# A change to a kernel

A Trainium2 kernel in raw Bass. Each change is traced through the code before it is run; then its result is given, and at the end why.

## The inputs

From the reference program:

~~~python
kernel_name = 'mk_flamingo_gated_d1_seqx_r4_16dc65'
~~~

The reference program's inputs, by name, type and shape:

~~~text
x: float32 [8, 256, 512]
ctx_2048: float32 [8, 256, 512]
mask_SxS2_bc0: bool [256, 256]
mask_BxS2_bk0: bool [8, 256]
g_xattn: float32 [1]
g_ffn: float32 [1]
L0_xattn_Wq: float32 [512, 512]
L0_xattn_bq: float32 [512]
L0_xattn_Wk: float32 [128, 512]
L0_xattn_bk: float32 [128]
L0_xattn_Wv: float32 [128, 512]
L0_xattn_bv: float32 [128]
L0_xattn_Wo: float32 [512, 512]
L0_xattn_bo: float32 [512]
L0_ffn_gate_w: float32 [512, 1536]
L0_ffn_up_w: float32 [512, 1536]
L0_ffn_down_w: float32 [1536, 512]
L0_ffn_gate_scale: float32 [1536]
L0_ffn_up_scale: float32 [1536]
L0_ffn_down_scale: float32 [512]
~~~

## The kernel

This version passes the check below. Parts that the changes do not touch are left out, as marked.

~~~python
import concourse.bass as bass
from concourse import mybir
from contextlib import ExitStack
NB, L, D = 8, 256, 512
H, G, HD = 32, 8, 16
HPG = H // G
F = 1536
P = 128
TT = L // P
KT = D // P
FT = F // P
PAIRS = H // 2
KV = G * HD
SX = 4.0
SWQK = 16.0
SWVO = 256.0
SQK = SX * SWQK
SSC = SQK * SQK * 4.0
SM = 2048.0
SA = 64.0
SF = 64.0
BIG = 1.0e30
STEPS = 32
SUMS_AT = 2
WHEN = {
    ("load_c", 0): -62, ("cT", 0): -60, ("cT", 1): -58, ("k", 0): -56, ("put_k", 0): -55, ("get_k", 0): -31,
    ("load_x", 0): -62, ("stats1", 0): -60, ("power", 0): -59, ("shift1", 0): -59, ("norm1", 0): -51,
    ("xT", 0): -50, ("xT", 1): -44, ("q", 0): -38, ("q", 1): -36, ("put_q", 0): -34, ("get_q", 0): -31,
    ("v", 0): -30, ("pad_row", 0): -30, ("padc", 0): -2,
    ("mrow", 0): -5, ("rows", 0): -4, ("mrow", 1): 11, ("rows", 1): 12,
    ("gather", 0): 19, ("den", 0): 35, ("gather", 1): 35, ("recip", 0): 39, ("load_xb", 0): 18, ("add_bo", 0): 21,
    ("spread", 0): 42, ("split_att", 0): 43, ("spread", 1): 44, ("split_att", 1): 45,
    ("out", 0): 48, ("out", 1): 50, ("power", 1): 51, ("shift2", 0): 51, ("norm2", 0): 53,
    ("x2T", 0): 54, ("x2T", 1): 56,
    **{("gu", c): 59 + 2 * c for c in range(FT)}, **{("fuse", c): 60 + 2 * c for c in range(FT)},
    **{("fsplit", c): 62 + 2 * c for c in range(FT)},
    ("down_a", 0): 83, ("down_b", 0): 85, ("down_a", 1): 87, ("down_b", 1): 89,
    ("add_y", 0): 86, ("store", 0): 87, ("add_y", 1): 90, ("store", 1): 91,
}
ROWS_AT = ((WHEN["mrow", 1] - SUMS_AT) // 4, (WHEN["mrow", 0] + STEPS - SUMS_AT) // 4)
CHAINS = {
    "a": [("cT", 0), ("cT", 1), ("k", 0), ("xT", 0), ("xT", 1), ("q", 0), ("q", 1), ("v", 0)],
    "b": [("spread", 0), ("spread", 1), ("out", 0), ("out", 1), ("x2T", 0), ("x2T", 1)],
    "c": [("gu", c) for c in range(FT)] + [("down", 0), ("down", 1)],
}
A_USES, B_USES, C_USES = (len(chain) for chain in CHAINS.values())
A_HIGH = A_USES - 1
A_PLACE = {piece: n + 1 for n, piece in enumerate(CHAINS["a"])}
BANK = {
    **{piece: 0 for chain in "ab" for piece in CHAINS[chain]},
    **{piece: 1 + n % 2 for n, piece in enumerate(CHAINS["c"])},
}
SETUP = ["Wk", "columns", "Wq0", "Wq1", "Wq2", "Wq3", "Wv", "mask", "Wo0", "Wo1", "Wo2", "Wo3"]
SETUP_AT = {0: (0, 2), 5: (2, 6), 22: (6, 8), 28: (8, 12)}
GATES_AT = 24
RING = 4
def bank_waits(piece, b):
    when = {**WHEN, ("down", 0): WHEN["down_a", 0], ("down", 1): WHEN["down_a", 1]}
    lines, counts = list(when), {}
    for name, chain in CHAINS.items():
        last = []
# ... lines 62 to 71 left out
def past(eng, sem, count):
    if not isinstance(count, int) or count > 0:
        eng.wait_ge(sem, count)
def place(j):
    at = L * (2 * (j % 2) + j // 2)
    return slice(at, at + L)
def there(r, off):
    return not isinstance(r, int) or 0 <= r + off < NB
def xattn_ffn(nc, x, ctx, mask_qk, mask_pad, g_att, g_ffn, Wq, bq, Wk, bk, Wv, bv, Wo, bo,
              gate_w, up_w, down_w, gate_s, up_s, down_s, ident_in, spread_in, out):
    f32, f16, f8, u8 = mybir.dt.float32, mybir.dt.float16, mybir.dt.float8e4, mybir.dt.uint8
    ALU, ACT, AX = mybir.AluOpType, mybir.ActivationFunctionType, mybir.AxisListType
    es = ExitStack()
    with es:
        def sb(name, shape, dt):
            return es.enter_context(nc.sbuf_tensor(name, shape, dt))
        def sem(name):
            return es.enter_context(nc.semaphore(name))
        wq_h, wq_l = sb("wq_h", [P, KT, D], f16), sb("wq_l", [P, KT, D], f16)
# ... lines 91 to 94 left out
        ident, spread = sb("ident", [P, P], f32), sb("spread", [2 * H, KT, P], f16)
# ... lines 96 to 109 left out
        xin, xn = sb("xin", [P, TT, D], f32), sb("xn", [P, TT, D], f32)
        cin = sb("cin", [P, TT, D], f32)
        xh, xl = sb("xh", [P, KT, L], f16), sb("xl", [P, KT, L], f16)
        ch, cl = sb("ch", [P, KT, L], f16), sb("cl", [P, KT, L], f16)
        qh, ql = sb("qh", [P, KT, L], f16), sb("ql", [P, KT, L], f16)
        kh, kl = sb("kh", [P, L], f16), sb("kl", [P, L], f16)
        qs = [sb(f"qs{i}", [P, PAIRS, L], f16) for i in range(2)]
        ks = [sb(f"ks{i}", [P, G, L], f16) for i in range(2)]
        va = [sb(f"va{i}", [P, TT, G, 32], f32) for i in range(2)]
        mq = [sb(f"mq{i}", [P, TT, L], f32) for i in range(2)]
        padrow = sb("padrow", [P, L], f32)
        padc = [sb(f"padc{i}", [P, TT], f32) for i in range(2)]
        mx, junk = sb("mx", [P, TT, H], f32), sb("junk", [P, 2 * HPG, L], mybir.dt.bfloat16)
        nm_h, nm_l = sb("nm_h", [H // 2, L], f16), sb("nm_l", [H // 2, L], f16)
        ws = sb("ws", [P, 4, HPG, L], f32)
        un = sb("un", [P, G, L], f32)
        att_u, att, den, rden = sb("att_u", [P, KT, L], f32), sb("att", [P, KT, L], f32), sb("den", [H, L], f32), sb("rden", [H, L], f32)
        rd = sb("rd", [2 * H, L], f16)
        at_h, at_l = sb("at_h", [P, KT, L], f16), sb("at_l", [P, KT, L], f16)
        xb, x2n = sb("xb", [P, TT, D], f32), sb("x2n", [P, TT, D], f32)
        x2 = [sb(f"x2_{i}", [P, TT, D], f32) for i in range(2)]
        h2_h, h2_l = sb("h2_h", [P, KT, L], f16), sb("h2_l", [P, KT, L], f16)
        th, ga = sb("th", [P, RING, L], f32), sb("ga", [P, RING, L], f32)
# ... lines 133 to 145 left out
        sc = [es.enter_context(nc.psum_tensor(f"sc{i}", [P, 2 * D], f32)) for i in range(2)]
        av = es.enter_context(nc.psum_tensor("av", [P, D], f32))
        work = [es.enter_context(nc.psum_tensor(f"work{i}", [P, D], f32)) for i in range(3)]
        q_dram = nc.dram_tensor("q_scratch", [2, D, L], f16, kind="Internal").ap()
        k_dram = nc.dram_tensor("k_scratch", [2, KV, L], f16, kind="Internal").ap()
# ... lines 151 to 154 left out
        ld_x, ld_c, ld_xb = sem("ld_x"), sem("ld_c"), sem("ld_xb")
# ... lines 156 to 159 left out
        a_ready, a_high, a_free = sem("a_ready"), sem("a_high"), sem("a_free")
        b_ready, b_free = sem("b_ready"), sem("b_free")
        c_ready, c_free = sem("c_ready"), sem("c_free")
        stats = [sem("stats1"), sem("stats2")]
# ... lines 164 to 166 left out
        shift = [sem("shift1"), sem("shift2")]
        normed = [sem("normed1"), sem("normed2")]
# ... lines 169 to 171 left out
        exp_done, av_ready, un_ready = sem("exp_done"), sem("av_ready"), sem("un_ready")
        mr_ready, mr_high, mr_free, mr_in = sem("mr_ready"), sem("mr_high"), sem("mr_free"), sem("mr_in")
# ... lines 174 to 183 left out
        x_v = x.rearrange("b (t p) f -> b p t f", p=P)
        c_v = ctx.rearrange("b (t p) f -> b p t f", p=P)
# ... lines 186 to 190 left out
        def iterations(eng, steps):
            for r in (-2, -1, 0, 1):
                steps(r, r % 2)
            with eng.Fori(1, 3) as j:
                for odd in (0, 1):
                    steps(2 * j + odd, odd)
            for r in (6, 7, 8, 9):
                steps(r, r % 2)
        def pieces(r, par, step):
            for (name, n), at in WHEN.items():
                if at % STEPS == step and there(r, -(at // STEPS)):
                    yield name, n, r - at // STEPS, (par - at // STEPS) % 2
        def m_unit(r, step):
            u, k = step // 4, step % 4
            if k > 1:
                return None
            off, g = (0, 5 + u) if u < 3 else (1, u - 3)
            return (off, g, k) if there(r, off) else None
        def weight(name):
            if name in ("Wk", "Wv"):
                return (wk_h[:, :, :], wk_l[:, :, :], SWQK) if name == "Wk" else (wv_h[:, :, :], wv_l[:, :, :], SWVO)
            k = int(name[2])
            return (wq_h[:, k, :], wq_l[:, k, :], SWQK) if name[1] == "q" else (wo_h[:, k, :], wo_l[:, k, :], SWVO)
        block = es.enter_context(nc.Block())
        @block.sync
        def _(sp):
            def passed(s, n):
                past(sp, s, n)
                if not isinstance(n, int):
                    sp.sem_inc(sp_passed, 1)
            sp.dma_start(ident[:, :], ident_in).then_inc(ld_ident, 16)
            sp.dma_start(st_k[:, :], Wk).then_inc(ld_wk, 16)
            sp.dma_start(cin[:, :, :], c_v[0]).then_inc(ld_c, 16)
            sp.dma_start(padc_u8[:, :], mask_pad.rearrange("b (t p) -> (b t) p", p=P)).then_inc(ld_cols, 16)
            sp.dma_start(rows_in[row_bq:row_bk, :], bq.rearrange("(t p) -> t p", p=P)).then_inc(ld_cols, 16)
            sp.dma_start(rows_in[row_bk:row_gs, :], bk.rearrange("(t p) -> t p", p=P)).then_inc(ld_cols, 16)
            sp.dma_start(rows_in[row_gs:row_us, :], gate_s.rearrange("(t p) -> t p", p=P)).then_inc(ld_cols, 16)
            sp.dma_start(rows_in[row_us:row_us + FT, :], up_s.rearrange("(t p) -> t p", p=P)).then_inc(ld_cols, 16)
            sp.dma_start(xin[:, :, :], x_v[0]).then_inc(ld_x, 16)
            sp.dma_start(st_q[:, :, :], Wq.rearrange("(t p) i -> p t i", p=P)).then_inc(ld_wq, 16)
            sp.dma_start(st_v[:, :], Wv).then_inc(ld_wv, 16)
# ... lines 232 to 234 left out
            sp.dma_start(tg[:, 1:2], g_ffn.partition_broadcast(P)).then_inc(ld_small, 16)
            sp.dma_start(spread[:, :, :], spread_in).then_inc(ld_small, 16)
            sp.dma_start(tgbo[:, :], bo.partition_broadcast(P)).then_inc(ld_small, 16)
            sp.dma_start(dsb[:, :], down_s.partition_broadcast(P)).then_inc(ld_small, 16)
# ... lines 239 to 242 left out
                sp.sem_inc(stored[t], 16)
            def slab(s):
                sp.wait_ge(f8_done, s - 1)
                dst = st_f[s % 2][:, :]
                if s >= 2 * KT:
                    dst = dst.rearrange("p (c n) -> p c n", c=3)
                sp.dma_start(dst, slabs[s][0]).then_inc(ld_f[s % 2], 16)
            def steps(r, par):
                for step in range(STEPS):
                    if isinstance(r, int) and r == -2 and step == 20:
                        sp.wait_ge(set_ready, 6)
                        sp.dma_start(st_q[:, :, :], Wo.rearrange("(t p) i -> p t i", p=P)).then_inc(ld_wo, 16)
                    for name, n, b, odd in pieces(r, par, step):
                        first = isinstance(b, int) and b == 0
                        if name == "load_x" and not first:
                            passed(normed[0], 2 * b)
                            sp.dma_start(xin[:, :, :], x_v[b]).then_inc(ld_x, 16)
                        if name == "load_c" and not first:
                            passed(a_ready, A_USES * (b - 1) + A_PLACE["cT", 1])
                            sp.dma_start(cin[:, :, :], c_v[b]).then_inc(ld_c, 16)
                        if name == "load_xb":
                            passed(b_free, B_USES * (b - 1) + 4)
                            sp.dma_start(xb[:, :, :], x_v[b]).then_inc(ld_xb, 16)
                        if name == "put_q":
                            passed(a_free, A_USES * b + A_PLACE["q", 1])
# ... lines 268 to 294 left out
                        if name == "rows":
                            passed(mr_free, 2 * b + n + 1)
                            for v, rows in ((0, nm_h), (1, nm_l)):
                                for hf in range(2):
                                    row = 64 * hf + 3 * HD + v
                                    sp.dma_start(qs[odd][row:row + 1, 8 * n:8 * n + 8, :],
                                                 rows[8 * hf:8 * hf + 8, :]).then_inc(mr_in, 16)
                        if name == "den":
                            passed(un_ready, 8 * (b + 1))
# ... lines 304 to 327 left out
        def _(pool):
            def passed(s, n):
                past(pool, s, n)
                if not isinstance(n, int):
                    pool.sem_inc(pool_passed, 1)
# ... lines 333 to 338 left out
            for i in range(2):
                last = pool.memset(ks[i][:, :, :], SM).then_inc(sm_rows, 1)
            pool.wait_ge(consts_pool, 1)
            def power(which, count):
                passed(vareps[which], count)
                pool.tensor_tensor(rs[which][:, :], ve[which][:, :], mhalf[:, :], ALU.pow).then_inc(rstd[which], 1)
            def pad_row(b, p_):
                if isinstance(b, int) and b == 0:
                    pool.wait_ge(ld_rows, 16)
                    pool.wait_ge(masks_f, 2)
                passed(mq_ready, 2 * b)
                pool.tensor_copy(padrow[:, :], padr_u8[:, b, :]).then_inc(mq_sum, 1)
                passed(mq_sum, 2 * b + 1)
                pool.tensor_scalar(padrow[:, :], padrow[:, :], -BIG, None, ALU.mult).then_inc(mq_sum, 1)
                passed(mq_sum, 2 * b + 2)
                passed(m_free, 16 * (b - 1))
                for t in range(TT):
                    pool.tensor_tensor(mq[p_][:, t, :], mask_q[:, t, :], padrow[:, :], ALU.add).then_inc(mq_ready, 1)
            def steps(r, par):
                for step in range(STEPS):
                    for name, n, b, odd in pieces(r, par, step):
                        if name == "pad_row":
                            pad_row(b, odd)
                        if name == "power":
                            power(n, b + 1)
                        if name == "fuse":
                            passed(c_free, C_USES * b + n + 1)
                            passed(fl_ready, FT * b + n + 1)
                            pool.tensor_tensor(ff[:, n % RING, :], ga[:, n % RING, :], up[:, n % RING, :],
                                               ALU.mult).then_inc(ff_done, 1)
                        if name == "fsplit":
                            split_low(b, n)
                        if name == "split_att":
                            passed(at_high, 2 * b + n + 1)
                            pool.tensor_tensor(at_l[:, 2 * n:2 * n + 2, :], att[:, 2 * n:2 * n + 2, :],
                                               at_h[:, 2 * n:2 * n + 2, :], ALU.subtract).then_inc(at_ready, 1)
                        if name == "add_y":
                            passed(c_free, C_USES * b + FT + n + 1)
                            pool.tensor_tensor(yt[:, n, :], yt[:, n, :], x2[odd][:, n, :], ALU.add).then_inc(y_ready, 1)
                        if name == "add_bo":
                            if isinstance(b, int) and b == 0:
                                pool.wait_ge(gates_ready, 1)
                            passed(ld_xb, 16 * (b + 1))
                            for t in range(TT):
                                last = pool.tensor_tensor(xb[:, t, :], xb[:, t, :], tgbo[:, :], ALU.add)
                            last.then_inc(xb_ready, 1)
                        if name == "padc":
                            if isinstance(b, int) and b == 0:
                                pool.wait_ge(columns_ready, 1)
                            passed(t_free, 16 * (b - 1))
                            cols = (padc_all[:, TT * b:TT * b + TT] if isinstance(b, int) else
                                    padc_all[:, bass.ds(TT * b, TT)])
                            pool.tensor_copy(padc[odd][:, :], cols).then_inc(padc_ready, 1)
            def split_low(b, c):
                passed(ff_high, FT * b + c + 1)
                if c == 0:
                    passed(c_ready, C_USES * b)
                pool.tensor_tensor(f_l[:, c, :], ff[:, c % RING, :], f_h[:, c, :], ALU.subtract).then_inc(fl_ready, 1)
            iterations(pool, steps)
        @block.scalar
        def _(act):
            def set_up(first, behind):
                for n in range(first, behind):
                    bank = sc[n % 4 // 2][:, D * (n % 2):D * (n % 2) + D]
                    if SETUP[n][0] == "W":
                        w_h, _, scale = weight(SETUP[n])
                        act.wait_ge(set_ready, n + 1)
                        act.activation(w_h, bank, ACT.Copy, scale=scale).then_inc(set_high, 1)
            def to_f8(s):
                act.wait_ge(ld_f[s % 2], 16 * (s // 2 + 1))
                src = st_f[s % 2][:, :]
                if s >= 2 * KT:
                    src = src.rearrange("p (c n) -> p c n", c=3)
                act.activation(slabs[s][1], src, ACT.Copy, saturate=False).then_inc(f8_done, 1)
            def steps(r, par):
                for step in range(STEPS):
                    u = step // 4
                    if isinstance(r, int) and r == -2 and step in SETUP_AT:
                        set_up(*SETUP_AT[step])
                    if isinstance(r, int) and r == -2 and step == GATES_AT:
                        act.wait_ge(ld_small, 96)
                        act.activation(tg[:, :], tg[:, :], ACT.Tanh).then_inc(tanh_g, 1)
                    if step == SUMS_AT and there(r, -1):
                        sums(r - 1, 7)
                    if step % 4 == SUMS_AT and u and there(r, 0):
                        sums(r, u - 1)
                    for name, n, b, odd in pieces(r, par, step):
                        if name == "norm1":
                            past(act, shift[0], b + 1)
                            past(act, a_ready, A_USES * (b - 1) + A_PLACE["xT", 1])
                            for t in range(TT):
                                act.activation(xn[:, t, :], xin[:, t, :], ACT.Identity, bias=nb_[0][:, t:t + 1],
                                               scale=rs[0][:, t:t + 1]).then_inc(normed[0], 1)
                        if name == "norm2":
                            past(act, shift[1], b + 1)
                            past(act, b_ready, B_USES * (b - 1) + 6)
                            for t in range(TT):
                                act.activation(x2n[:, t, :], x2[odd][:, t, :], ACT.Identity, bias=nb_[1][:, t:t + 1],
                                               scale=rs[1][:, t:t + 1]).then_inc(normed[1], 1)
                        if name == "xT":
                            act.wait_ge(a_ready, A_USES * b + A_PLACE[name, n])
                            act.activation(xh[:, 2 * n:2 * n + 2, :], work[BANK[name, n]][:, :].rearrange("p (k l) -> p k l", k=2), ACT.Copy).then_inc(a_high, 1)
                        if name == "q":
                            act.wait_ge(a_ready, A_USES * b + A_PLACE[name, n])
                            past(act, q_out, 32 * b)
                            act.activation(qh[:, 2 * n, :], work[BANK[name, n]][:, 0:L], ACT.Identity, bias=bq_c[:, 2 * n:2 * n + 1])
                            act.activation(qh[:, 2 * n + 1, :], work[BANK[name, n]][:, L:2 * L], ACT.Identity,
                                           bias=bq_c[:, 2 * n + 1:2 * n + 2]).then_inc(a_high, 1)
                        if name == "cT":
                            act.wait_ge(a_ready, A_USES * b + A_PLACE[name, n])
                            act.activation(ch[:, 2 * n:2 * n + 2, :], work[BANK[name, n]][:, :].rearrange("p (k l) -> p k l", k=2), ACT.Copy,
                                           scale=SX).then_inc(a_high, 1)
                        if name == "k":
                            if isinstance(b, int) and b == 0:
                                act.wait_ge(set_free, 2)
                            act.wait_ge(a_ready, A_USES * b + A_PLACE[name, n])
                            past(act, k_out, 32 * b)
                            act.activation(kh[:, :], work[BANK[name, n]][:, 0:L], ACT.Identity, bias=bk_c[:, :]).then_inc(a_high, 1)
                        if name == "mrow":
                            act.wait_ge(mr_ready, 2 * b + n + 1)
                            past(act, mr_in, 64 * (2 * b + n))
                            act.activation(nm_h[:, :], av[0:H // 2, 0:L], ACT.Copy, scale=-1.0 / SM).then_inc(mr_high, 1)
                        if name == "split_att":
                            act.wait_ge(b_free, B_USES * b + n + 1)
                            past(act, b_ready, B_USES * (b - 1) + 4)
                            act.activation(at_h[:, 2 * n:2 * n + 2, :], att[:, 2 * n:2 * n + 2, :], ACT.Copy).then_inc(at_high, 1)
                        if name == "x2T":
                            act.wait_ge(b_ready, B_USES * b + n + 5)
                            past(act, c_ready, C_USES * (b - 1) + FT)
                            act.activation(h2_h[:, 2 * n:2 * n + 2, :], work[BANK[name, n]][:, :].rearrange("p (k l) -> p k l", k=2), ACT.Copy).then_inc(x2_high, 1)
                        if name == "gu":
                            act.wait_ge(c_ready, C_USES * b + n + 1)
                            act.wait_ge(ff_done, FT * b + n + 1)
                            act.activation(up[:, n % RING, :], work[BANK[name, n]][:, L:2 * L], ACT.Copy,
                                           scale=fuse_s[:, n:n + 1])
                            act.activation(th[:, n % RING, :], work[BANK[name, n]][:, 0:L], ACT.Tanh,
                                           scale=tanh_s[:, n:n + 1]).then_inc(tanh_done, 1)
                        if name == "fsplit":
                            split_high(b, n)
                    if step % 4 > 1 and there(r, 0):
                        n = 16 * r + 2 * u + step % 4 - 1
                        act.wait_ge(t_free, n)
                        unit = 2 * (u % 2) + step % 4 - 2
                        act.activation(ws[:, unit, :, :], ws[:, unit, :, :], ACT.Exp, scale=1.0 / SSC).then_inc(exp_done, 1)
                    if isinstance(r, int) and (r == -1 or r == 0 and step < 16) and step % 4 == 3:
                        s = step // 4 + (0 if r == -1 else 8)
                        if s < len(slabs):
                            to_f8(s)
            def split_high(b, c):
                act.wait_ge(ff_done, RING + FT * b + c + 1)
                if c == 0:
                    past(act, c_ready, C_USES * b)
                act.activation(f_h[:, c, :], ff[:, c % RING, :], ACT.Copy).then_inc(ff_high, 1)
            def sums(b, g):
                act.wait_ge(av_ready, 8 * b + g + 1)
                past(act, att_in[g // 4], 128 * b)
                past(act, den_in, 64 * b)
                act.activation(un[:, g, :], av[:, 0:L], ACT.Copy).then_inc(un_ready, 1)
            iterations(act, steps)
        @block.vector
        def _(dve):
            def passed(s, n):
                past(dve, s, n)
                if not isinstance(n, int):
                    dve.sem_inc(dve_passed, 1)
            def gates():
                dve.wait_ge(tanh_g, 1)
                dve.tensor_scalar(tgbo[:, :], tgbo[:, :], tg[:, 0:1], None, ALU.mult)
                dve.tensor_scalar(tgo[:, :], tg[:, 0:1], 1.0 / (SWVO * SA), None, ALU.mult)
                dve.tensor_scalar(dsb[:, :], dsb[:, :], tg[:, 1:2], 1.0 / SF, ALU.mult, ALU.mult).then_inc(gates_ready, 1)
# ... lines 509 to 534 left out
            def tile_stats(which, b, t, src):
                dve.bn_stats(bst[which][:, t, :], src[:, t, :]).then_inc(stats[which], 1)
            def piece(name, n, b, odd):
# ... lines 538 to 542 left out
                if name in ("shift1", "shift2"):
                    i = int(name[-1]) - 1
                    dve.wait_ge(rstd[i], b + 1)
                    dve.scalar_tensor_tensor(out=nb_[i][:, :], in0=mv[i][:, :, 0], scalar=-1.0, in1=rs[i][:, :],
                                             op0=ALU.mult, op1=ALU.mult).then_inc(shift[i], 1)
                if name == "xT":
                    dve.wait_ge(a_high, A_HIGH * b + A_PLACE[name, n])
                    dve.tensor_tensor(xl[:, 2 * n:2 * n + 2, :], work[BANK[name, n]][:, :].rearrange("p (k l) -> p k l", k=2),
                                      xh[:, 2 * n:2 * n + 2, :], ALU.subtract).then_inc(a_free, 1)
                if name == "q":
                    dve.wait_ge(a_high, A_HIGH * b + A_PLACE[name, n])
                    dve.scalar_tensor_tensor(out=ql[:, 2 * n, :], in0=work[BANK[name, n]][:, 0:L], scalar=bq_c[:, 2 * n:2 * n + 1],
                                             in1=qh[:, 2 * n, :], op0=ALU.add, op1=ALU.subtract)
                    dve.scalar_tensor_tensor(out=ql[:, 2 * n + 1, :], in0=work[BANK[name, n]][:, L:2 * L], scalar=bq_c[:, 2 * n + 1:2 * n + 2],
                                             in1=qh[:, 2 * n + 1, :], op0=ALU.add, op1=ALU.subtract).then_inc(a_free, 1)
                if name == "cT":
                    dve.wait_ge(a_high, A_HIGH * b + A_PLACE[name, n])
                    dve.scalar_tensor_tensor(out=cl[:, 2 * n:2 * n + 2, :], in0=work[BANK[name, n]][:, :].rearrange("p (k l) -> p k l", k=2),
                                             scalar=SX, in1=ch[:, 2 * n:2 * n + 2, :], op0=ALU.mult,
                                             op1=ALU.subtract).then_inc(a_free, 1)
                if name == "k":
                    dve.wait_ge(a_high, A_HIGH * b + A_PLACE[name, n])
                    dve.scalar_tensor_tensor(out=kl[:, :], in0=work[BANK[name, n]][:, 0:L], scalar=bk_c[:, :],
                                             in1=kh[:, :], op0=ALU.add, op1=ALU.subtract).then_inc(a_free, 1)
                if name == "v":
                    dve.wait_ge(a_ready, A_USES * b + A_PLACE[name, n])
                    if isinstance(b, int) and b < 2:
                        dve.wait_ge(consts_pool, 1)
                    past(dve, av_ready, 8 * (b - 1))
                    for t in range(TT):
                        last = dve.scalar_tensor_tensor(
                            out=va[odd][:, t, :, 0:HD],
                            in0=work[BANK[name, n]][:, KV * t:KV * (t + 1)].rearrange("p (g d) -> p g d", d=HD),
                            scalar=1.0 / (SX * SWVO), in1=bv_b[:, :].rearrange("p (g d) -> p g d", d=HD),
                            op0=ALU.mult, op1=ALU.add)
                    last.then_inc(a_free, 1)
                if name == "mrow":
                    dve.wait_ge(mr_high, 2 * b + n + 1)
                    dve.scalar_tensor_tensor(out=nm_l[:, :], in0=av[0:H // 2, 0:L], scalar=-1.0 / SM, in1=nm_h[:, :],
                                             op0=ALU.mult, op1=ALU.subtract).then_inc(mr_free, 1)
                if name == "recip":
                    dve.wait_ge(den_in, 64 * (b + 1))
                    dve.reciprocal(rden[:, :], den[:, :]).then_inc(recip_done, 1)
                    dve.wait_ge(recip_done, b + 1)
                    past(dve, b_ready, B_USES * (b - 1) + 2)
                    dve.tensor_scalar(rd[0:H, :], rden[:, :], SA, None, ALU.mult).then_inc(rd_high, 1)
                    dve.wait_ge(rd_high, b + 1)
                    dve.scalar_tensor_tensor(out=rd[H:2 * H, :], in0=rden[:, :], scalar=SA, in1=rd[0:H, :], op0=ALU.mult,
                                             op1=ALU.subtract).then_inc(rd_ready, 1)
                if name == "spread":
                    dve.wait_ge(b_ready, B_USES * b + n + 1)
                    dve.wait_ge(att_in[n], 128 * (b + 1))
                    dve.tensor_tensor(att[:, 2 * n:2 * n + 2, :], work[BANK[name, n]][:, :].rearrange("p (k l) -> p k l", k=2),
                                      att_u[:, 2 * n:2 * n + 2, :], ALU.mult).then_inc(b_free, 1)
                if name == "out":
                    dve.wait_ge(b_ready, B_USES * b + n + 3)
                    dve.wait_ge(xb_ready, b + 1)
                    past(dve, y_ready, 2 * (b - 1))
                    dve.scalar_tensor_tensor(out=x2[odd][:, n, :], in0=work[BANK[name, n]][:, :], scalar=tgo[:, :], in1=xb[:, n, :],
                                             op0=ALU.mult, op1=ALU.add).then_inc(b_free, 1)
                    dve.wait_ge(b_free, B_USES * b + n + 3)
                    tile_stats(1, b, n, x2[odd])
                    if n == 1:
                        variance(1, b)
                if name == "x2T":
                    dve.wait_ge(x2_high, 2 * b + n + 1)
                    dve.tensor_tensor(h2_l[:, 2 * n:2 * n + 2, :], work[BANK[name, n]][:, :].rearrange("p (k l) -> p k l", k=2),
                                      h2_h[:, 2 * n:2 * n + 2, :], ALU.subtract).then_inc(b_free, 1)
                if name == "gu":
                    dve.wait_ge(tanh_done, FT * b + n + 1)
                    dve.wait_ge(ff_done, FT * b + n + 1)
                    dve.scalar_tensor_tensor(out=ga[:, n % RING, :], in0=th[:, n % RING, :], scalar=1.0,
                                             in1=work[BANK[name, n]][:, 0:L], op0=ALU.add,
                                             op1=ALU.mult).then_inc(c_free, 1)
                if name == "down_b":
                    dve.wait_ge(c_ready, C_USES * b + FT + n + 1)
                    dve.wait_ge(stored[n], 16 * (b + 1))
                    dve.tensor_tensor(yt[:, n, :], work[BANK["down", n]][:, :], dsb[:, :], ALU.mult).then_inc(c_free, 1)
            def variance(which, b):
                passed(stats[which], 2 * (b + 1))
                for t in range(TT):
                    last = dve.bn_aggr(mv[which][:, t, :], bst[which][:, t, :])
                last.then_inc(bnagg[which], 1)
                dve.wait_ge(bnagg[which], b + 1)
                dve.tensor_scalar(ve[which][:, :], mv[which][:, :, 1], 1e-5, 1.0 / (SX * SX), ALU.add,
                                  ALU.mult).then_inc(vareps[which], 1)
            def steps(r, par):
                for step in range(STEPS):
                    u, k = step // 4, step % 4
                    unit = m_unit(r, step)
                    if unit is not None:
                        off, g, t = unit
                        b, p_ = r + off, (par if off == 0 else 1 - par)
                        past(dve, mq_ready, 2 * (b + 1))
                        past(dve, m_free, 16 * b + 2 * g + t - 1)
                        passed(m_ready, 16 * b + 2 * g + t + 1)
                        for j in range(HPG):
                            pair, hf = 2 * g + j // 2, j % 2
                            col = 16 * (g // 4) + 8 * hf + pair % 8
                            last = dve.tensor_tensor_reduce(junk[:, HPG * t + j, :], sc[k][:, place(j)], mq[p_][:, t, :], 1.0,
                                                            -3.4e38, ALU.add, ALU.max, mx[:, t, col:col + 1])
                        last.then_inc(m_free, 1)
                    if k > 1 and there(r, 0):
                        kt = k - 2
                        past(dve, padc_ready, r + 1)
                        dve.wait_ge(t_ready, 16 * r + 2 * u + kt + 1)
                        past(dve, av_ready, 8 * r + u - 1)
                        dve.scalar_tensor_tensor(
                            out=ws[:, 2 * (u % 2) + kt, :, :], in0=sc[kt][:, :].rearrange("p (j l) -> p j l", j=HPG),
                            scalar=padc[par][:, kt:kt + 1], in1=mask_k[:, kt:kt + 1, :].broadcast_to([P, HPG, L]),
                            op0=ALU.add, op1=ALU.add).then_inc(t_free, 1)
                    late = pieces(r, par, step - 1) if step else pieces(r - 1, 1 - par, STEPS - 1)
                    for name, n, b, odd in late:
                        piece(name, n, b, odd)
                    if isinstance(r, int) and r == -2:
                        if step == 14:
                            dve.wait_ge(ld_mask, 16)
                            dve.tensor_copy(mask_f[:, :, :], mask_u8[:, :, :]).then_inc(masks_f, 1)
                            dve.wait_ge(masks_f, 1)
                        if step in SETUP_AT:
                            set_up(*SETUP_AT[step])
                        if step == GATES_AT:
                            gates()
            iterations(dve, steps)
        @block.tensor
        def _(pe):
            mm = pe.matmul
            THREE = lambda wh, wl, dh, dl: ((wh, dh), (wh, dl), (wl, dh))
# ... lines 671 to 698 left out
            def work_bank(piece, b):
                for chain, count in bank_waits(piece, b).items():
                    past(pe, {"a": a_free, "b": b_free, "c": c_free}[chain], count)
                return work[BANK[piece]]
            def maxima(b, g, t, p_, k):
                if g == 0 and t == 0:
                    pe.wait_ge(qs_in, 96 * (b + 1))
                    pe.wait_ge(ks_in, 96 * (b + 1))
                    if isinstance(b, int) and b == 0:
                        pe.wait_ge(set_free, len(SETUP))
                past(pe, m_free, 16 * b + 2 * g - 1 + t)
                past(pe, t_free, 16 * (b - 1) + 2 * (g + 2) + t + 1 if g < 6 else 16 * b + 2 * (g - 6) + t + 1)
                for j in range(HPG):
                    pair, at = 2 * g + j // 2, 64 * (j % 2)
                    last = mm(sc[k][:, place(j)], qs[p_][at:at + 3 * HD, pair, t * P:(t + 1) * P],
                              ks[p_][at:at + 3 * HD, g, :], start=True, stop=True)
                last.then_inc(m_ready, 1)
            def scores(b, g, kt, p_):
                if g in (0, 4) and kt == 0:
                    pe.wait_ge(mr_in, 64 * (2 * b + g // 4 + 1))
                past(pe, t_free, 16 * b + 2 * g + kt - 1)
                done = 16 * b + 2 * (g + 5) + kt + 1
                past(pe, m_free, min(done, 16 * NB) if isinstance(done, int) else done)
                for j in range(HPG):
                    pair, at = 2 * g + j // 2, 64 * (j % 2)
                    last = mm(sc[kt][:, place(j)], ks[p_][at:at + 3 * HD + 2, g, kt * P:(kt + 1) * P],
                              qs[p_][at:at + 3 * HD + 2, pair, :], start=True, stop=True)
                last.then_inc(t_ready, 1)
            def weighted(b, g, p_):
                pe.wait_ge(exp_done, 16 * b + 2 * g + 2)
                past(pe, un_ready, 8 * b + g)
                rows = 2 * b + (1 if g < ROWS_AT[0] else 2 if g < ROWS_AT[1] else 3)
                past(pe, mr_free, min(rows, 2 * NB) if isinstance(rows, int) else rows)
                for kt in range(TT):
                    for j in range(HPG):
                        last = mm(av[32 * j:32 * (j + 1), 0:L], va[p_][:, kt, g, :],
                                  ws[:, 2 * (g % 2) + kt, 2 * (j % 2) + j // 2, :],
                                  start=kt == 0, stop=kt == TT - 1)
                last.then_inc(av_ready, 1)
            def piece(name, n, b):
                if name == "xT":
                    if n == 0:
                        pe.wait_ge(normed[0], 2 * (b + 1))
                    bank = work_bank((name, n), b)
                    for i in range(2):
                        for t in range(TT):
                            last = pe.transpose(bank[:, L * i + P * t:L * i + P * (t + 1)],
                                                xn[:, t, (2 * n + i) * P:(2 * n + i + 1) * P], ident[:, :])
                    last.then_inc(a_ready, 1)
                if name == "q":
                    if isinstance(b, int) and b == 0 and n == 0:
                        pe.wait_ge(set_free, 6)
                    bank = work_bank((name, n), b)
                    for i in range(2):
                        cols = slice((2 * n + i) * P, (2 * n + i + 1) * P)
                        for k in range(KT):
                            for s, (w, d) in enumerate(THREE(wq_h, wq_l, xh, xl)):
                                last = mm(bank[:, L * i:L * (i + 1)], w[:, k, cols], d[:, k, :], start=k == 0 and s == 0,
                                          stop=k == KT - 1 and s == 2)
                    last.then_inc(a_ready, 1)
                if name == "cT":
                    if n == 0:
                        pe.wait_ge(ld_c, 16 * (b + 1))
                    bank = work_bank((name, n), b)
                    for i in range(2):
                        for t in range(TT):
                            last = pe.transpose(bank[:, L * i + P * t:L * i + P * (t + 1)],
                                                cin[:, t, (2 * n + i) * P:(2 * n + i + 1) * P], ident[:, :])
                    last.then_inc(a_ready, 1)
                if name == "k":
                    if isinstance(b, int) and b == 0:
                        pe.wait_ge(set_free, 1)
                    bank = work_bank((name, n), b)
                    for k in range(KT):
                        for s, (w, d) in enumerate(THREE(wk_h, wk_l, ch, cl)):
                            last = mm(bank[:, 0:L], w[:, k, :], d[:, k, :], start=k == 0 and s == 0,
                                      stop=k == KT - 1 and s == 2)
                    last.then_inc(a_ready, 1)
                if name == "v":
                    if isinstance(b, int) and b == 0:
                        pe.wait_ge(set_free, 7)
                    bank = work_bank((name, n), b)
                    for t in range(TT):
                        for k in range(KT):
                            for s, (w, d) in enumerate(THREE(wv_h, wv_l, ch, cl)):
                                last = mm(bank[:, KV * t:KV * (t + 1)], d[:, k, t * P:(t + 1) * P], w[:, k, :],
                                          start=k == 0 and s == 0, stop=k == KT - 1 and s == 2)
                    last.then_inc(a_ready, 1)
                if name == "mrow":
                    pe.wait_ge(m_free, 16 * b + 8 * (n + 1))
# ... lines 789 to 808 left out
                if name == "x2T":
                    if n == 0:
                        pe.wait_ge(normed[1], 2 * (b + 1))
                    bank = work_bank((name, n), b)
                    for i in range(2):
# ... lines 814 to 831 left out
                if name in ("down_a", "down_b"):
                    half = name == "down_b"
                    bank = work[BANK["down", n]] if half else work_bank(("down", n), b)
                    if n == 0:
                        pe.wait_ge(fl_ready, RING + FT * b + (FT if half else FT // 2))
                    if not isinstance(b, int):
                        pe.sem_inc(pe_passed, 1)
# ... lines 839 to 844 left out
            def steps(r, par):
                for step in range(STEPS):
                    u, k = step // 4, step % 4
                    if isinstance(r, int) and r == -2 and step in SETUP_AT:
                        set_up(*SETUP_AT[step])
                    unit = m_unit(r, step)
                    if unit is not None:
                        off, g, t = unit
                        maxima(r + off, g, t, par if off == 0 else 1 - par, k)
                    if k > 1 and there(r, 0):
                        scores(r, u, k - 2, par)
                    if step == SUMS_AT and there(r, -1):
                        weighted(r - 1, 7, 1 - par)
                    if k == SUMS_AT and u and there(r, 0):
                        weighted(r, u - 1, par)
                    for name, n, b, odd in pieces(r, par, step):
                        piece(name, n, b)
            iterations(pe, steps)
_INS = ["x", "ctx_2048", "mask_SxS2_bc0", "mask_BxS2_bk0", "g_xattn", "g_ffn", "L0_xattn_Wq", "L0_xattn_bq",
        "L0_xattn_Wk", "L0_xattn_bk", "L0_xattn_Wv", "L0_xattn_bv", "L0_xattn_Wo", "L0_xattn_bo", "L0_ffn_gate_w",
        "L0_ffn_up_w", "L0_ffn_down_w", "L0_ffn_gate_scale", "L0_ffn_up_scale", "L0_ffn_down_scale"]
def kernel(**inputs):
    import numpy as np
    import concourse.bacc as bacc
    from concourse.bass_utils import run_bass_kernel_spmd
    nc = bacc.Bacc("TRN2", target_bir_lowering=False, num_devices=1)
    arrays, args = {}, []
    to = np.zeros((2, H, KT, P), np.float16)
# ... lines 873 to 877 left out
    for name in _INS + list(consts):
# ... lines 879 to 882 left out
        args.append(nc.dram_tensor(f"in_{name}", a.shape, mybir.dt.from_np(a.dtype), kind="ExternalInput").ap())
    args.append(nc.dram_tensor("out_x", (NB, L, D), mybir.dt.float32, kind="ExternalOutput").ap())
# ... lines 885 to 888 left out
~~~

## The check

Each version is built for the chip and then run in the instruction-level simulator with its race detector on. The run must end, and the outputs must be finite and agree with the reference within bounds. A version can fail by a data race, a semaphore race, a deadlock, NaN or inf, wrong values, a read of memory that it has not written, or a refusal by the build. The simulator fills memory that was never written with NaN and refuses most reads of bytes that still belong to an earlier tile.

## Change 1, to the kernel above

~~~diff
--- before.py
+++ after.py
@@ -21,23 +21,9 @@
 SF = 64.0
 BIG = 1.0e30
 STEPS = 32
-SUMS_AT = 2
-WHEN = {
-    ("load_c", 0): -62, ("cT", 0): -60, ("cT", 1): -58, ("k", 0): -56, ("put_k", 0): -55, ("get_k", 0): -31,
-    ("load_x", 0): -62, ("stats1", 0): -60, ("power", 0): -59, ("shift1", 0): -59, ("norm1", 0): -51,
-    ("xT", 0): -50, ("xT", 1): -44, ("q", 0): -38, ("q", 1): -36, ("put_q", 0): -34, ("get_q", 0): -31,
-    ("v", 0): -30, ("pad_row", 0): -30, ("padc", 0): -2,
-    ("mrow", 0): -5, ("rows", 0): -4, ("mrow", 1): 11, ("rows", 1): 12,
-    ("gather", 0): 19, ("den", 0): 35, ("gather", 1): 35, ("recip", 0): 39, ("load_xb", 0): 18, ("add_bo", 0): 21,
-    ("spread", 0): 42, ("split_att", 0): 43, ("spread", 1): 44, ("split_att", 1): 45,
-    ("out", 0): 48, ("out", 1): 50, ("power", 1): 51, ("shift2", 0): 51, ("norm2", 0): 53,
-    ("x2T", 0): 54, ("x2T", 1): 56,
-    **{("gu", c): 59 + 2 * c for c in range(FT)}, **{("fuse", c): 60 + 2 * c for c in range(FT)},
-    **{("fsplit", c): 62 + 2 * c for c in range(FT)},
-    ("down_a", 0): 83, ("down_b", 0): 85, ("down_a", 1): 87, ("down_b", 1): 89,
-    ("add_y", 0): 86, ("store", 0): 87, ("add_y", 1): 90, ("store", 1): 91,
-}
-ROWS_AT = ((WHEN["mrow", 1] - SUMS_AT) // 4, (WHEN["mrow", 0] + STEPS - SUMS_AT) // 4)
+SUMS_AT = (1, 2)
+WHEN = {('load_c', 0): -64, ('load_x', 0): -64, ('cT', 0): -60, ('cT', 1): -57, ('k', 0): -53, ('put_k', 0): -52, ('get_k', 0): -31, ('stats1', 0): -60, ('power', 0): -59, ('shift1', 0): -59, ('norm1', 0): -51, ('xT', 0): -50, ('xT', 1): -44, ('q', 0): -38, ('q', 1): -36, ('put_q', 0): -34, ('get_q', 0): -31, ('v', 0): -30, ('pad_row', 0): -30, ('padc', 0): -2, ('mrow', 0): -5, ('rows', 0): -4, ('mrow', 1): 11, ('rows', 1): 12, ('gather', 0): 19, ('den', 0): 35, ('gather', 1): 35, ('recip', 0): 38, ('load_xb', 0): 18, ('add_bo', 0): 21, ('spread', 0): 42, ('split_att', 0): 43, ('spread', 1): 44, ('split_att', 1): 45, ('out', 0): 48, ('out', 1): 50, ('power', 1): 51, ('shift2', 0): 51, ('norm2', 0): 53, ('x2T', 0): 54, ('x2T', 1): 56, ('gu', 0): 59, ('gu', 1): 61, ('gu', 2): 63, ('gu', 3): 65, ('gu', 4): 67, ('gu', 5): 69, ('gu', 6): 71, ('gu', 7): 73, ('gu', 8): 75, ('gu', 9): 77, ('gu', 10): 79, ('gu', 11): 81, ('fuse', 0): 60, ('fuse', 1): 62, ('fuse', 2): 64, ('fuse', 3): 66, ('fuse', 4): 68, ('fuse', 5): 70, ('fuse', 6): 72, ('fuse', 7): 74, ('fuse', 8): 76, ('fuse', 9): 78, ('fuse', 10): 80, ('fuse', 11): 82, ('fsplit', 0): 62, ('fsplit', 1): 64, ('fsplit', 2): 66, ('fsplit', 3): 68, ('fsplit', 4): 70, ('fsplit', 5): 72, ('fsplit', 6): 74, ('fsplit', 7): 76, ('fsplit', 8): 78, ('fsplit', 9): 80, ('fsplit', 10): 82, ('fsplit', 11): 84, ('down_a', 0): 83, ('down_b', 0): 87, ('down_a', 1): 85, ('down_b', 1): 89, ('add_y', 0): 88, ('store', 0): 89, ('add_y', 1): 90, ('store', 1): 91}
+ROWS_AT = ((WHEN["mrow", 1] - SUMS_AT[1]) // 4, (WHEN["mrow", 0] + STEPS - SUMS_AT[1]) // 4)
 CHAINS = {
     "a": [("cT", 0), ("cT", 1), ("k", 0), ("xT", 0), ("xT", 1), ("q", 0), ("q", 1), ("v", 0)],
     "b": [("spread", 0), ("spread", 1), ("out", 0), ("out", 1), ("x2T", 0), ("x2T", 1)],
@@ -49,6 +35,7 @@
 BANK = {
     **{piece: 0 for chain in "ab" for piece in CHAINS[chain]},
     **{piece: 1 + n % 2 for n, piece in enumerate(CHAINS["c"])},
+    ('k', 0): 2,
 }
 SETUP = ["Wk", "columns", "Wq0", "Wq1", "Wq2", "Wq3", "Wv", "mask", "Wo0", "Wo1", "Wo2", "Wo3"]
 SETUP_AT = {0: (0, 2), 5: (2, 6), 22: (6, 8), 28: (8, 12)}
@@ -120,6 +107,7 @@
         padrow = sb("padrow", [P, L], f32)
         padc = [sb(f"padc{i}", [P, TT], f32) for i in range(2)]
         mx, junk = sb("mx", [P, TT, H], f32), sb("junk", [P, 2 * HPG, L], mybir.dt.bfloat16)
+        nm = sb("nm", [H // 2, L], f32)
         nm_h, nm_l = sb("nm_h", [H // 2, L], f16), sb("nm_l", [H // 2, L], f16)
         ws = sb("ws", [P, 4, HPG, L], f32)
         un = sb("un", [P, G, L], f32)
@@ -249,11 +237,16 @@
                 sp.dma_start(dst, slabs[s][0]).then_inc(ld_f[s % 2], 16)
             def steps(r, par):
                 for step in range(STEPS):
+                    if isinstance(r, int) and r == -2 and step == 8:
+                        sp.wait_ge(a_ready, A_PLACE["cT", 1])
+                        sp.dma_start(cin[:, :, :], c_v[1]).then_inc(ld_c, 16)
                     if isinstance(r, int) and r == -2 and step == 20:
+                        sp.wait_ge(normed[0], 2)
+                        sp.dma_start(xin[:, :, :], x_v[1]).then_inc(ld_x, 16)
                         sp.wait_ge(set_ready, 6)
                         sp.dma_start(st_q[:, :, :], Wo.rearrange("(t p) i -> p t i", p=P)).then_inc(ld_wo, 16)
                     for name, n, b, odd in pieces(r, par, step):
-                        first = isinstance(b, int) and b == 0
+                        first = isinstance(b, int) and b < 2
                         if name == "load_x" and not first:
                             passed(normed[0], 2 * b)
                             sp.dma_start(xin[:, :, :], x_v[b]).then_inc(ld_x, 16)
@@ -368,6 +361,9 @@
                                                ALU.mult).then_inc(ff_done, 1)
                         if name == "fsplit":
                             split_low(b, n)
+                        if name == "mrow":
+                            passed(mr_high, 2 * b + n + 1)
+                            pool.tensor_tensor(nm_l[:, :], nm[:, :], nm_h[:, :], ALU.subtract).then_inc(mr_free, 1)
                         if name == "split_att":
                             passed(at_high, 2 * b + n + 1)
                             pool.tensor_tensor(at_l[:, 2 * n:2 * n + 2, :], att[:, 2 * n:2 * n + 2, :],
@@ -418,9 +414,9 @@
                     if isinstance(r, int) and r == -2 and step == GATES_AT:
                         act.wait_ge(ld_small, 96)
                         act.activation(tg[:, :], tg[:, :], ACT.Tanh).then_inc(tanh_g, 1)
-                    if step == SUMS_AT and there(r, -1):
+                    if step == SUMS_AT[1] and there(r, -1):
                         sums(r - 1, 7)
-                    if step % 4 == SUMS_AT and u and there(r, 0):
+                    if step % 4 == SUMS_AT[1] and u and there(r, 0):
                         sums(r, u - 1)
                     for name, n, b, odd in pieces(r, par, step):
                         if name == "norm1":
@@ -457,6 +453,7 @@
                         if name == "mrow":
                             act.wait_ge(mr_ready, 2 * b + n + 1)
                             past(act, mr_in, 64 * (2 * b + n))
+                            act.activation(nm[:, :], av[0:H // 2, 0:L], ACT.Copy, scale=-1.0 / SM)
                             act.activation(nm_h[:, :], av[0:H // 2, 0:L], ACT.Copy, scale=-1.0 / SM).then_inc(mr_high, 1)
                         if name == "split_att":
                             act.wait_ge(b_free, B_USES * b + n + 1)
@@ -576,10 +573,6 @@
                             scalar=1.0 / (SX * SWVO), in1=bv_b[:, :].rearrange("p (g d) -> p g d", d=HD),
                             op0=ALU.mult, op1=ALU.add)
                     last.then_inc(a_free, 1)
-                if name == "mrow":
-                    dve.wait_ge(mr_high, 2 * b + n + 1)
-                    dve.scalar_tensor_tensor(out=nm_l[:, :], in0=av[0:H // 2, 0:L], scalar=-1.0 / SM, in1=nm_h[:, :],
-                                             op0=ALU.mult, op1=ALU.subtract).then_inc(mr_free, 1)
                 if name == "recip":
                     dve.wait_ge(den_in, 64 * (b + 1))
                     dve.reciprocal(rden[:, :], den[:, :]).then_inc(recip_done, 1)
@@ -724,17 +717,17 @@
                     last = mm(sc[kt][:, place(j)], ks[p_][at:at + 3 * HD + 2, g, kt * P:(kt + 1) * P],
                               qs[p_][at:at + 3 * HD + 2, pair, :], start=True, stop=True)
                 last.then_inc(t_ready, 1)
-            def weighted(b, g, p_):
-                pe.wait_ge(exp_done, 16 * b + 2 * g + 2)
-                past(pe, un_ready, 8 * b + g)
-                rows = 2 * b + (1 if g < ROWS_AT[0] else 2 if g < ROWS_AT[1] else 3)
-                past(pe, mr_free, min(rows, 2 * NB) if isinstance(rows, int) else rows)
-                for kt in range(TT):
-                    for j in range(HPG):
-                        last = mm(av[32 * j:32 * (j + 1), 0:L], va[p_][:, kt, g, :],
-                                  ws[:, 2 * (g % 2) + kt, 2 * (j % 2) + j // 2, :],
-                                  start=kt == 0, stop=kt == TT - 1)
-                last.then_inc(av_ready, 1)
+            def weighted(b, g, kt, p_):
+                pe.wait_ge(exp_done, 16 * b + 2 * g + kt + 1)
+                if kt == 0:
+                    past(pe, un_ready, 8 * b + g)
+                    rows = 2 * b + (1 if g < ROWS_AT[0] else 2 if g < ROWS_AT[1] else 3)
+                    past(pe, mr_high, min(rows, 2 * NB) if isinstance(rows, int) else rows)
+                for j in range(HPG):
+                    last = mm(av[32 * j:32 * (j + 1), 0:L], va[p_][:, kt, g, :],
+                              ws[:, 2 * (g % 2) + kt, 2 * (j % 2) + j // 2, :], start=kt == 0, stop=kt == TT - 1)
+                if kt == TT - 1:
+                    last.then_inc(av_ready, 1)
             def piece(name, n, b):
                 if name == "xT":
                     if n == 0:
@@ -853,12 +846,15 @@
                         maxima(r + off, g, t, par if off == 0 else 1 - par, k)
                     if k > 1 and there(r, 0):
                         scores(r, u, k - 2, par)
-                    if step == SUMS_AT and there(r, -1):
-                        weighted(r - 1, 7, 1 - par)
-                    if k == SUMS_AT and u and there(r, 0):
-                        weighted(r, u - 1, par)
+                    if k in SUMS_AT and u == 0 and there(r, -1):
+                        weighted(r - 1, 7, SUMS_AT.index(k), 1 - par)
+                    if k in SUMS_AT and u > 0 and there(r, 0):
+                        weighted(r, u - 1, SUMS_AT.index(k), par)
                     for name, n, b, odd in pieces(r, par, step):
                         piece(name, n, b)
+                    if isinstance(r, int) and r in (-1, 0):
+                        for _ in range(3):
+                            mm(work[1][:, :], wq_h[:, 0, 0:P], wq_h[:, 0, :], start=True, stop=True)
             iterations(pe, steps)
 _INS = ["x", "ctx_2048", "mask_SxS2_bc0", "mask_BxS2_bk0", "g_xattn", "g_ffn", "L0_xattn_Wq", "L0_xattn_bq",
         "L0_xattn_Wk", "L0_xattn_bk", "L0_xattn_Wv", "L0_xattn_bv", "L0_xattn_Wo", "L0_xattn_bo", "L0_ffn_gate_w",
~~~

### Trace

1. Hunks in order.
 - `SUMS_AT` becomes `(1, 2)`. `WHEN` is rewritten: load_c/load_x -64, cT1 -57, k -53, put_k -52, recip 38, down_a1 85, down_b0 87, add_y0 88, store0 89.
 - `BANK` gains `('k', 0): 2`, so k goes from `work[0]` to `work[2]`.
 - New SBUF tensor `nm` [16, L] f32.
 - SP loads batch 1 into `cin` and `xin` at r=-2, steps 8 and 20; `first` covers b<2.
 - Pool takes over `nm_l` (`mr_high`, `mr_free`); ACT adds a write of `nm`; DVE's mrow block goes.
 - `weighted` is split by kt, with `exp_done` waits per kt and `mr_high` in place of `mr_free`.
 - PE adds three matmuls into `work[1]` per step at r=-1 and r=0.

2. Early loads. cT1 of batch 0 is at -57: r=-2, step 7. SP at step 8 waits `a_ready` >= 2, which cT1's last transpose gives, then overwrites `cin`. PE waits `ld_c` >= 32 for batch 1. Batch 2 loads at r=0 step 0, waiting `a_ready` >= 10, which is cT1 of batch 1 (r=-1, step 7). For `xin`, SP at step 20 waits `normed[0]` >= 2, given by norm1 at step 13. `bn_stats` reads `xin` earlier in the chain stats, variance, power, shift, norm1. Batch 2 waits `normed[0]` >= 4. None of these waits needs a later SP instruction. Counts agree.

3. mrow operands. ACT writes `nm`, then `nm_h` with `.then_inc(mr_high, 1)`. ScalarE is strict FIFO, so the increment on the second covers the first. Pool waits `mr_high` >= 2b+n+1 and reads only SBUF, which is legal for GpSimd. The value nm - nm_h equals the removed expression. Can ACT overwrite `nm` while Pool reads? The next ACT mrow waits `mr_in` >= 64*(2b+n); those DMAs were issued after SP passed `mr_free`. That wait closes it, and it covers `nm_l` too.

4. The removed DVE block carried `wait_ge(mr_high)`. Did it protect `mx`, which DVE rewrites? mrow 0 of batch b reads the first half at step 27 of r=b-1. DVE next writes that half at step 12 of r=b, after `passed(m_ready, 16*(b+1)+1)`. PE raises that from a matmul behind mrow in program order, and the Trainium skill's TensorE page says matmuls complete in order. The second half is read at step 11 and next written at step 28, by the same argument. Covered.

5. `weighted` timing. Group g runs kt=0 at step 4(g+1)+1 and kt=1 one step later. mrow uses steps 11 and 27, where k=3, so nothing splits an accumulation in `av`. `ROWS_AT` = ((11-2)//4, (27-2)//4) = (2, 6). g=1 starts at step 9 and g=2 at 13; g=5 at 25 and g=6 at 29. So the counts 2b+1, 2b+2, 2b+3 hold. The only reader of `av` at mrow is now ACT, so `mr_high` suffices. `exp_done` for (g,kt) is 16b+2g+kt+1, matching ACT's order. `ws` reuse waits `av_ready`, still raised at kt=1. The split holds.

6. Down pieces. Order is now a0 (bank 1, step 19), a1 (bank 2, step 21), b0 (step 23), b1 (step 25). The n=0 pieces wait `fl_ready`; a1 follows a0's half wait and b1 follows b0's full wait. The partial sums sit in different banks. `c_free` still rises for down 0, then down 1, matching add_y. The matmuls themselves are left out.

7. Filler matmuls write `work[1]` at r=-1 and 0. gu 0 of batch 0 is at 59, r=1 step 27, and no chain a or b piece has bank 1, so no reader exists yet. `wq_h` was covered by `set_free` >= 6 at r=-2 step 26. The output is 512 fp32, one bank. Harmless.

8. k in bank 2: the PSUM side. k runs at step 11, gu 7 (bank 2) at step 9, gu 9 at 13, and down 1 holds the bank over steps 21 to 25. No overlap by schedule; cross-chain counts come from `bank_waits`, whose body is partly left out.

9. k in bank 2: the operand side. What makes PE wait until `ch` and `cl` are written? The k piece prints only `pe.wait_ge(set_free, 1)` for b=0 and `bank = work_bank((name, n), b)`, then reads `d[:, k, :]` for k=0..3 through `THREE(wk_h, wk_l, ch, cl)`. Slices 2:4 are written for cT1 by ACT (`ch`) and DVE (`cl`, `.then_inc(a_free, 1)`). Before the change, k shared bank 0 with cT1, so the bank wait was `a_free` >= 2, which also proved both operands written. In bank 2 the preceding user is gu 7, whose count for batch 0 is negative and skipped.

10. Does some other PE wait between steps 7 and 11 supply `a_free` >= 2? At r=-2: `set_up` runs at steps 0, 5, 22, 28. `m_unit` gives nothing, since r+1 = -1. `scores` and `weighted` do not run. spread 0 at step 10 belongs to r=b+1, so it first exists at r=1. For r>=1 and batches 3 on, that bank-0 spread hides the gap; for batches 0, 1 and 2 nothing does. At r=-1 the work at steps 7 to 11 is only filler. `set_free` >= 1 concerns the Wk setup and says nothing of cT1.

11. Batch 0 by hand: PE issues the cT1 transposes, then k's matmuls. `a_ready` = 2 releases ACT, which writes `ch[:, 2:4]`, then `a_high` releases DVE, which writes `cl[:, 2:4]`. PE meanwhile goes through k=0 and k=1 and then reads `ch[:, 2]` and `cl[:, 2]`, with no semaphore ordering them. cT1's own bank wait gives only `a_free` >= 1, which covers slices 0:2. Unless the unseen part of `bank_waits` adds a same-chain wait regardless of bank, which its name and its `BANK` lookup do not suggest, this is an unordered read against two engines' writes.

12. Ranking: the first fault met is k of batch 0 at r=-2 step 11, unordered with the ACT and DVE writes of `ch` and `cl`; NaN from unwritten `cl` could be the same fault's other face. Deadlock finds no support, and the mrow and weighted changes are covered. The forecast is a data race in SBUF, with the remaining doubt in the hidden body of `bank_waits`.

Verdict before the run: it fails with a data race (chance of passing: 23 in 100).

### Result

The version read memory that it had not written, or went out of bounds.

~~~text
RuntimeError: Attempt to read data for sbuf tensor cl (id: 44) accessed memory that's uninitialized
~~~

## Trying a fix

Steps 9 to 11 found this fault: `cl` (id: 44) is the operand that `k` reads through `THREE(wk_h, wk_l, ch, cl)` before DVE fills it for `cT` 1. Moving `k` to bank 2 removed the implied wait on `a_free` for `A_PLACE["cT", 1]`; `k` must state it itself.

~~~diff
--- before.py
+++ after.py
@@ -762,4 +762,5 @@
                     if isinstance(b, int) and b == 0:
                         pe.wait_ge(set_free, 1)
+                    pe.wait_ge(a_free, A_USES * b + A_PLACE["cT", 1])
                     bank = work_bank((name, n), b)
                     for k in range(KT):
~~~

The count 8b + 2 is reached only when DVE has finished `cl` for `cT` 1, after ACT finished `ch`, so all slices are written. DVE reaches that piece at step 8 without needing PE's `k` at step 11, so no cycle arises. `q` and `v` keep their bank 0 waits. The risk left is a second fault hidden behind this one, mainly in the cross-chain counts of `bank_waits` for bank 2 or in the left-out lines. Chance of passing: 86 in 100.

The patched version passed the check.

The run confirms that the wait ends the failure with `k` still in bank 2; the patched version was not run on a chip. It cures the fault and undoes no line of the change. It gives up only a possible overlap of `k`'s first two slices with cT1's copies. From batch 2 on, `scores` already gives this order. Batch 1's gap was never tested alone. No other printed read lost its wait this way. That `k`'s bank wait stopped covering cT1 rests on left-out lines of `bank_waits`; the failing run and the passing patch bear it out.

## Why change 1 failed

The deciding rule: a matmul must be ordered by a semaphore after every write of the slices it reads. A bank wait gives that order while the count it waits for reaches that of the last piece that makes those operands, as it did when cT1 was the previous user of bank 0.

A chip could be harmed: the Trainium skill's architecture page says engines run independently and synchronise only through semaphores. Without the wait, k could use stale bytes of `cl` or `ch`.

The trace in hindsight. Steps 9 to 11 reached the right line, but step 12 gave it the wrong class. Step 12 says "NaN from unwritten `cl` could be the same fault's other face" and still forecasts a race. It never asked what `cl[:, 2:4]` holds at batch 0. The only printed writer is DVE's cT piece, and k at r=-2 step 11 is the first reader. The stated check refuses reads of unwritten memory, so a too-early first read pointed to that failure.

Step 10 is also wrong on batch 2: "for batches 0, 1 and 2 nothing does". At r=0 step 11 `scores(0, 2, 1, 0)` precedes k and waits `m_free` >= 16. That is DVE's unit at step 9, issued after cT1's `cl` write in the `late` pieces of step 8. VectorE is strict FIFO by the skill's PSUM page, so batch 2 is ordered. Batches 0 and 1 are exposed. At batch 1 the bytes hold batch 0's data, so the same gap there would be a race (not run). The patched version waits without a condition on `b`, so it closes both.

Step 9 names the skipped count for batch 0 only; by the schedule it belongs to batch b-4, so it is skipped for batches 0 to 3.

To carry over. When a piece moves to another PSUM bank, check whether its old bank wait also ordered its SBUF operands. If the unordered read can come before the first ever write of those bytes, an uninitialized read may be reported in place of a race.
